# A change to a kernel

A Trainium2 kernel in Tile for eight cores. Each change is traced through the code before it is run; then its result is given, and at the end why.

## The reference

~~~python
import numpy as np
import jax
import jax.numpy as jnp
def _softmax(x, axis=-1):
    return jax.nn.softmax(x, axis=axis)
def _gelu(x):
    return jax.nn.gelu(x, approximate=True)
def _silu(x):
    return jax.nn.silu(x)
def _sigmoid(x):
    return jax.nn.sigmoid(x)
def _layernorm(x, axis=-1, eps=1e-5):
    m = jnp.mean(x, axis=axis, keepdims=True)
    v = jnp.var(x, axis=axis, keepdims=True)
    return (x - m) / jnp.sqrt(v + eps)
def _scatter_add(tgt, idx, src, axis=0):
    return tgt.at[idx].add(src)
def _segment_sum(src, seg, n):
    return jax.ops.segment_sum(src, seg, n)
kernel_name = 'mk_conv_seq_d1_conv_nchw128_649724'
def setup_float32(seed: int = 0):
    np.random.seed(seed)
    _w = jnp.asarray
    def _rec_inputs():
        import jax
        import jax.numpy as jnp
        _gk = jax.random.key(0)
        x = -0.0003482 + 1 * jax.random.normal(jax.random.fold_in(_gk, 1), (16, 128, 96, 96), jnp.float32)
        return x
    x = _rec_inputs()
    def _L0_conv_setup():
        import jax, jax.numpy as jnp
        import numpy as np
        from jax import lax
        B, C, H, W = (16, 128, 96, 96)
        HEADS = 8
        HEAD_DIM = C // HEADS
        HID = 4 * C
        EPS = 1e-05
        def _layernorm(x, w, b):
            mu = jnp.mean(x, axis=-1, keepdims=True)
            var = jnp.mean(jnp.square(x - mu), axis=-1, keepdims=True)
            return (x - mu) / jnp.sqrt(var + EPS) * w + b
        def _l2norm(x):
            n = jnp.sqrt(jnp.sum(jnp.square(x), axis=-1, keepdims=True))
            return x / jnp.maximum(n, 1e-12)
        def _attention(xn, wq, wk, wv, wp):
            b, h, w, c = xn.shape
            q = xn @ wq.T
            k = xn @ wk.T
            v = xn @ wv.T
            def split(t):
                return t.reshape(b, h * w, HEADS, HEAD_DIM).transpose(0, 2, 3, 1)
            q, k, v = (split(q), split(k), split(v))
            q = _l2norm(q)
            k = _l2norm(k)
            scale = HEAD_DIM ** (-0.5)
            attn = jnp.einsum('bhcn,bhdn->bhcd', q, k) * scale
            attn = jax.nn.softmax(attn, axis=-1)
            out = jnp.einsum('bhcd,bhdn->bhcn', attn, v)
            out = out.transpose(0, 3, 1, 2).reshape(b, h, w, c)
            return out @ wp.T
        def _ffn(xn_nchw, w_in, w_dw, w_out):
            h1 = jnp.einsum('bchw,oc->bohw', xn_nchw, w_in[:, :, 0, 0])
            h2 = lax.conv_general_dilated(h1, w_dw, window_strides=(1, 1), padding=((1, 1), (1, 1)), dimension_numbers=('NCHW', 'OIHW', 'NCHW'), feature_group_count=HID)
            h3 = jax.nn.gelu(h2, approximate=False)
            return jnp.einsum('bchw,oc->bohw', h3, w_out[:, :, 0, 0])
        key = jax.random.key(0)
        ks = jax.random.split(key, 12)
        def lin(k, o, i):
            return (jax.random.normal(k, (o, i), jnp.float32) / np.sqrt(i)).astype(jnp.float32)
        return {'x': jax.random.normal(ks[0], (B, C, H, W), jnp.float32), 'ln1_w': jnp.ones((C,), jnp.float32), 'ln1_b': jnp.zeros((C,), jnp.float32), 'wq': lin(ks[1], C, C), 'wk': lin(ks[2], C, C), 'wv': lin(ks[3], C, C), 'wp': lin(ks[4], C, C), 'ln2_w': jnp.ones((C,), jnp.float32), 'ln2_b': jnp.zeros((C,), jnp.float32), 'w_in': (jax.random.normal(ks[5], (HID, C, 1, 1), jnp.float32) / np.sqrt(C)).astype(jnp.float32), 'w_dw': (jax.random.normal(ks[6], (HID, 1, 3, 3), jnp.float32) / 3.0).astype(jnp.float32), 'w_out': (jax.random.normal(ks[7], (C, HID, 1, 1), jnp.float32) / np.sqrt(HID)).astype(jnp.float32)}
    _L0_conv_all = _L0_conv_setup()
    _L0_conv_in = {k: v for k, v in _L0_conv_all.items() if k in ('ln1_w', 'ln1_b', 'wq', 'wk', 'wv', 'wp', 'ln2_w', 'ln2_b', 'w_in', 'w_dw', 'w_out', )}
    del _L0_conv_all
    return {
        "x": x,
        "L0_conv_ln1_w": _L0_conv_in["ln1_w"],
        "L0_conv_ln1_b": _L0_conv_in["ln1_b"],
        "L0_conv_wq": _L0_conv_in["wq"],
        "L0_conv_wk": _L0_conv_in["wk"],
        "L0_conv_wv": _L0_conv_in["wv"],
        "L0_conv_wp": _L0_conv_in["wp"],
        "L0_conv_ln2_w": _L0_conv_in["ln2_w"],
        "L0_conv_ln2_b": _L0_conv_in["ln2_b"],
        "L0_conv_w_in": _L0_conv_in["w_in"],
        "L0_conv_w_dw": _L0_conv_in["w_dw"],
        "L0_conv_w_out": _L0_conv_in["w_out"],
    }
def reference_float32(x, L0_conv_ln1_w, L0_conv_ln1_b, L0_conv_wq, L0_conv_wk, L0_conv_wv, L0_conv_wp, L0_conv_ln2_w, L0_conv_ln2_b, L0_conv_w_in, L0_conv_w_dw, L0_conv_w_out):
    import jax
    import jax.numpy as jnp
    def _L0_conv_ref(x, ln1_w, ln1_b, wq, wk, wv, wp, ln2_w, ln2_b, w_in, w_dw, w_out):
        import jax, jax.numpy as jnp
        import numpy as np
        from jax import lax
        B, C, H, W = (16, 128, 96, 96)
        HEADS = 8
        HEAD_DIM = C // HEADS
        HID = 4 * C
        EPS = 1e-05
        def _layernorm(x, w, b):
            mu = jnp.mean(x, axis=-1, keepdims=True)
            var = jnp.mean(jnp.square(x - mu), axis=-1, keepdims=True)
            return (x - mu) / jnp.sqrt(var + EPS) * w + b
        def _l2norm(x):
            n = jnp.sqrt(jnp.sum(jnp.square(x), axis=-1, keepdims=True))
            return x / jnp.maximum(n, 1e-12)
        def _attention(xn, wq, wk, wv, wp):
            b, h, w, c = xn.shape
            q = xn @ wq.T
            k = xn @ wk.T
            v = xn @ wv.T
            def split(t):
                return t.reshape(b, h * w, HEADS, HEAD_DIM).transpose(0, 2, 3, 1)
            q, k, v = (split(q), split(k), split(v))
            q = _l2norm(q)
            k = _l2norm(k)
            scale = HEAD_DIM ** (-0.5)
            attn = jnp.einsum('bhcn,bhdn->bhcd', q, k) * scale
            attn = jax.nn.softmax(attn, axis=-1)
            out = jnp.einsum('bhcd,bhdn->bhcn', attn, v)
            out = out.transpose(0, 3, 1, 2).reshape(b, h, w, c)
            return out @ wp.T
        def _ffn(xn_nchw, w_in, w_dw, w_out):
            h1 = jnp.einsum('bchw,oc->bohw', xn_nchw, w_in[:, :, 0, 0])
            h2 = lax.conv_general_dilated(h1, w_dw, window_strides=(1, 1), padding=((1, 1), (1, 1)), dimension_numbers=('NCHW', 'OIHW', 'NCHW'), feature_group_count=HID)
            h3 = jax.nn.gelu(h2, approximate=False)
            return jnp.einsum('bchw,oc->bohw', h3, w_out[:, :, 0, 0])
        x_hwc = x.transpose(0, 2, 3, 1)
        xn1 = _layernorm(x_hwc, ln1_w, ln1_b)
        attn_out = _attention(xn1, wq, wk, wv, wp)
        x = x + attn_out.transpose(0, 3, 1, 2)
        x_hwc = x.transpose(0, 2, 3, 1)
        xn2 = _layernorm(x_hwc, ln2_w, ln2_b).transpose(0, 3, 1, 2)
        x = x + _ffn(xn2, w_in, w_dw, w_out)
        return x
    def _gn(v, G=32, eps=1e-5):
        B_, C_, H_, W_ = v.shape
        g = v.reshape(B_, G, C_ // G, H_, W_)
        m = jnp.mean(g, axis=(2, 3, 4), keepdims=True)
        s = jnp.var(g, axis=(2, 3, 4), keepdims=True)
        return ((g - m) / jnp.sqrt(s + eps)).reshape(v.shape)
    def _ln_c(v, eps=1e-6):
        m = jnp.mean(v, axis=1, keepdims=True)
        s = jnp.var(v, axis=1, keepdims=True)
        return (v - m) / jnp.sqrt(s + eps)
    def _ln_t(v, eps=1e-5):
        m = jnp.mean(v, axis=-1, keepdims=True)
        s = jnp.var(v, axis=-1, keepdims=True)
        return (v - m) / jnp.sqrt(s + eps)
    def _to_tokens(v):
        B_, C_, H_, W_ = v.shape
        return v.reshape(B_, C_, H_ * W_).transpose(0, 2, 1)
    def _from_tokens(t, like):
        B_, C_, H_, W_ = like.shape
        return t.transpose(0, 2, 1).reshape(B_, C_, H_, W_)
    x = _L0_conv_ref(x, L0_conv_ln1_w, L0_conv_ln1_b, L0_conv_wq, L0_conv_wk, L0_conv_wv, L0_conv_wp, L0_conv_ln2_w, L0_conv_ln2_b, L0_conv_w_in, L0_conv_w_dw, L0_conv_w_out)
    return x
def setup_inputs():
    return {k: jnp.asarray(v).astype(jnp.bfloat16) for k, v in setup_float32(0).items()}
def reference(**inputs):
    out = reference_float32(**{k: v.astype(jnp.float32) for k, v in inputs.items()})
    return jax.tree.map(lambda v: v.astype(jnp.bfloat16), out)
~~~

## The kernel

This version passes the check below. Lines that stand in the diff are not repeated here, as marked.

~~~python
import concourse.bass as bass
import concourse.tile as tile
from concourse import mybir
from concourse.libnrt import PhysicalAddress, logical_to_physical_core_id
from concourse.kernels.custom_comms.operand import get_peer_info
F32 = mybir.dt.float32
BF = mybir.dt.bfloat16
H16 = mybir.dt.float16
I32 = mybir.dt.int32
ALU = mybir.AluOpType
ACTF = mybir.ActivationFunctionType
ENG = mybir.EngineType
AX = mybir.AxisListType
C, H, W = 128, 96, 96
NT = H * W
IMGS = 2
NCH = 6
CR = H // NCH
CT = CR * W
HT = 384
TT = CT // 128
NB = 4
VW = 100
EPS = 1e-5
P = "L0_conv_"
def input_shard_spec():
    return {"x": (("core_a", "core_b", "hbm"), None, None, None)}
def kernel(tc, ins, outs):
    nc = tc.nc
# ... lines 30 to 35 stand in the diff
        const = ctx.enter_context(tc.tile_pool(name="const", bufs=1))
        work = ctx.enter_context(tc.tile_pool(name="work", bufs=2))
        psum = ctx.enter_context(tc.tile_pool(name="psum", bufs=2, space=bass.MemoryType.PSUM))
        def pair(dt=F32):
            w = 512 if dt == F32 else 1024
# ... lines 41 to 47 stand in the diff
            for k in range(NCH):
                SP.dma_start(out=xs[i][:, k * CT:(k + 1) * CT], in_=xi[:, k * CT:(k + 1) * CT])
        def load(name, ap, shape, dt=BF):
            t = const.tile(shape, dt, name=name)
            S.dma_start(out=t[:], in_=ap)
            return t
        wqkv = const.tile([128, 4, 128], BF, name="wqkv")
        for n, key in enumerate(("wq", "wk", "wv", "wp")):
            S.dma_start(out=wqkv[:, n, :], in_=ins[P + key][:, :])
        w_in = load("w_in", ins[P + "w_in"].rearrange("(b o) i p q -> o b (i p q)", b=NB), [128, NB, 128])
        w_dw = load("w_dw", ins[P + "w_dw"].rearrange("(b o) i y z -> o b (i y) z", b=NB), [128, NB, 3, 3])
        w_out = load("w_out", ins[P + "w_out"].rearrange("o i p q -> o (i p q)"), [128, 512])
        lnp_b = const.tile([128, 4], BF, name="lnp_b")
        for n, key in enumerate(("ln1_w", "ln1_b", "ln2_w", "ln2_b")):
            S.dma_start(out=lnp_b[:, n:n + 1], in_=ins[P + key].rearrange("(c o) -> c o", o=1))
        ident = const.tile([128, 128], BF, name="ident")
        identf = const.tile([128, 128], F32, name="identf")
        identh = const.tile([128, 128], H16, name="identh")
        G.memset(identf[:], 0.0)
        G.affine_select(out=identf[:], in_=identf[:], compare_op=ALU.not_equal, fill=1.0, base=0,
                        pattern=[[-1, 128]], channel_multiplier=1)
        cmat = const.tile([128, 128], BF, name="cmat")
        V.tensor_scalar(out=cmat[:], in0=identf[:], scalar1=-1.0 / 128, scalar2=None, op0=ALU.add)
        V.tensor_copy(out=ident[:], in_=identf[:])
        V.tensor_copy(out=identh[:], in_=identf[:])
        onesd = const.tile([128, 1], BF, name="onesd")
        V.memset(onesd[:], 1.0 / 128)
        onesf = const.tile([128, 1], F32, name="onesf")
        V.memset(onesf[:], 1.0)
        nhalf = const.tile([128, TT], F32, name="nhalf")
        G.memset(nhalf[:], -0.5)
        mask = const.tile([128, 8, 16], F32, name="mask")
        G.memset(mask[:], 0.0)
        G.affine_select(out=mask[:], in_=mask[:], compare_op=ALU.is_ge, fill=-1e30, base=0,
                        pattern=[[-16, 8], [0, 16]], channel_multiplier=1)
        G.affine_select(out=mask[:], in_=mask[:], compare_op=ALU.is_ge, fill=-1e30, base=15,
                        pattern=[[16, 8], [0, 16]], channel_multiplier=-1)
# ... lines 85 to 92 stand in the diff
                    o = (2 * p + h) * HT
# ... lines 94 to 100 stand in the diff
            ve = work.tile([128, TT], F32, name="ve", bufs=3)
            V.tensor_scalar(out=ve[:], in0=vp[:, 0:TT], scalar1=EPS, scalar2=None, op0=ALU.add)
            r = work.tile([128, TT], F32, name="r", bufs=3)
            if first:
                S.activation(r[:], ve[:], ACTF.Sqrt)
                V.reciprocal(ve[:], r[:])
                r = ve
            else:
# ... lines 109 to 116 stand in the diff
                    for t in range(3):
                        PE.matmul(ps[:, h, t * 128:(t + 1) * 128], lhsT=R[:, (2 * p + h) * 3 + t, :],
                                  rhs=ident[:], start=True, stop=True)
                sl = slice(2 * p * HT, 2 * (p + 1) * HT)
                V.tensor_tensor(out=dst[:, sl].rearrange("c (h t) -> c h t", h=2),
                                in0=xc[:, sl].rearrange("c (h t) -> c h t", h=2),
                                in1=ps[:, :, 0:HT], op=ALU.mult)
        zb = [const.tile([128, H + 2, W], BF, name=f"z{i}") for i in range(IMGS)]
        for i in range(IMGS):
            G.memset(zb[i][:, 0, :], 0.0)
# ... lines 127 to 149 stand in the diff
        aw = {}
        def attn_weights():
            tp = pair(BF)
            for n in range(4):
                PE.transpose(tp[:, 0, n * 128:(n + 1) * 128], wqkv[:, n, :], ident[:])
            wT = work.tile([128, 2, 128], F32, name="wqkT", tag="pr", bufs=1)
            V.tensor_copy(out=wT[:], in_=tp[:, 0, 0:256].rearrange("p (a b) -> p a b", a=2))
            wpT = const.tile([128, 128], F32, name="wpT")
            V.tensor_copy(out=wpT[:], in_=tp[:, 0, 384:512])
            wvf = const.tile([128, 128], F32, name="wvf")
            V.tensor_copy(out=wvf[:], in_=wqkv[:, 2, :])
            aT = const.tile([128, 256], F32, name="aT")
            V.tensor_scalar(out=aT[:], in0=wT[:].rearrange("p a b -> p (a b)"), scalar1=ln1w, scalar2=None, op0=ALU.mult)
            bp = one()
            PE.matmul(bp[0:1, 0:256], lhsT=ln1b, rhs=wT[:].rearrange("p a b -> p (a b)"), start=True, stop=True)
            brow = const.tile([1, 256], F32, name="brow")
            V.tensor_copy(out=brow[:], in_=bp[0:1, 0:256])
            aw.update(wpT=wpT, wvf=wvf, aT=aT, brow=brow)
        mts = {}
        def attention(i):
            aT, brow, wpT, wvf = (aw[n] for n in ("aT", "brow", "wpT", "wvf"))
            gs = work.tile([128, 129], F32, name="gs", bufs=1)
            V.tensor_copy(out=gs[:], in_=gps[i][:, 0:129])
            ps = one()
# ... lines 174 to 184 stand in the diff
            V.scalar_tensor_tensor(out=qk0[:], in0=brow[:], scalar=float(NT), in1=ps[0:1, 0:256], op0=ALU.mult, op1=ALU.add)
            pr = work.tile([128, 256], F32, name="pr", tag="pr", bufs=1)
# ... lines 187 to 192 stand in the diff
                PE.matmul(ps[:, n:n + 1], lhsT=pr0[:, n * 128:(n + 1) * 128], rhs=onesf[0:1, :], start=False, stop=True)
            n2 = work.tile([128, 2], F32, name="n2", bufs=1)
            V.tensor_scalar(out=n2[:], in0=ps[:, 0:2], scalar1=1e-24, scalar2=None, op0=ALU.max)
            rn = work.tile([128, 2], F32, name="rn", bufs=1)
# ... lines 197 to 207 stand in the diff
            V.scalar_tensor_tensor(out=lg[:], in0=ps[:, 0:128], scalar=rq[:], in1=mask[:].rearrange("p a b -> p (a b)"),
                                   op0=ALU.mult, op1=ALU.add)
            mx = work.tile([128, 1], F32, name="mx", bufs=1)
            V.tensor_reduce(out=mx[:], in_=lg[:], axis=AX.X, op=ALU.max, negate=True)
            ex = work.tile([128, 128], F32, name="ex", bufs=1)
            sm = work.tile([128, 1], F32, name="sm", bufs=1)
            S.activation(ex[:], lg[:], ACTF.Exp, bias=mx[:], accum_out=sm[:])
            rs = work.tile([128, 1], F32, name="rs", bufs=1)
# ... lines 216 to 236 stand in the diff
            wf = const.tile([128, NB, 3, 3], F32, name="wf")
            V.tensor_copy(out=wf[:], in_=w_dw[:])
            u = const.tile([128, NB, 6, 3], F32, name="u")
            g0, g1, g2 = (wf[:, :, n, :] for n in range(3))
            t = const.tile([128, NB, 3], F32, name="ut")
            def ts(o, i0, s):
                V.tensor_scalar(out=o, in0=i0, scalar1=s, scalar2=None, op0=ALU.mult)
            def stt(o, i0, s, i1):
                V.scalar_tensor_tensor(out=o, in0=i0, scalar=s, in1=i1, op0=ALU.mult, op1=ALU.add)
            ts(u[:, :, 0, :], g0, 0.25)
            V.tensor_tensor(out=t[:], in0=g0, in1=g2, op=ALU.add)
            ts(t[:], t[:], -1.0 / 6)
            stt(u[:, :, 1, :], g1, -1.0 / 6, t[:])
            stt(u[:, :, 2, :], g1, 1.0 / 6, t[:])
            t2 = const.tile([128, NB, 3], F32, name="ut2")
            ts(t2[:], g0, 1.0 / 24)
            stt(t2[:], g2, 1.0 / 6, t2[:])
            stt(u[:, :, 3, :], g1, 1.0 / 12, t2[:])
            stt(u[:, :, 4, :], g1, -1.0 / 12, t2[:])
            V.tensor_copy(out=u[:, :, 5, :], in_=g2)
            for b in range(NB):
                wu = work.tile([128, 18, 128], H16, name="wu", tag="h3", bufs=2)
                G.tensor_tensor(out=wu[:], in0=w_in[:, b, :].unsqueeze(1).to_broadcast([128, 18, 128]),
                                in1=u[:, b, :, :].rearrange("p a b -> p (a b)").unsqueeze(2).to_broadcast([128, 18, 128]),
                                op=ALU.mult)
                for g in range(3):
                    ps = pair(H16)
                    for n in range(6):
# ... lines 265 to 278 stand in the diff
                    o = (2 * p + h) * HT
# ... lines 280 to 300 stand in the diff
            Dv = D[:].rearrange("c i t w -> c t i w")
            V.tensor_tensor(out=Dv, in0=z[:, r0 + 2:r0 + 18, :].rearrange("c (t i) w -> c t i w", i=4),
                            in1=z[:, r0:r0 + 16, :].rearrange("c (t i) w -> c t i w", i=4), op=ALU.subtract)
            D4 = work.tile([128, 2, 4, W], H16, name="D4", tag="h768", bufs=2)
            V.tensor_scalar(out=D4[:], in0=D[:, 0:2], scalar1=4.0, scalar2=None, op0=ALU.mult)
            for n, j in enumerate((0, 5)):
                V.tensor_tensor(out=vo(j), in0=D[:, 2 + n], in1=D4[:, n], op=ALU.subtract)
            D2 = work.tile([128, 4, W], H16, name="D2", bufs=1)
            V.tensor_scalar(out=D2[:], in0=D[:, 1], scalar1=2.0, scalar2=None, op0=ALU.mult)
            G.tensor_tensor(out=vo(3), in0=D[:, 2], in1=D2[:], op=ALU.add)
# ... lines 311 to 432 stand in the diff
~~~

## The check

Each version is built for the chip and then run in the instruction-level simulator with its race detector on. The run must end, and the outputs must be finite and agree with the reference within bounds. A version can fail by a data race, a semaphore race, a deadlock, NaN or inf, wrong values, a read of memory that it has not written, or a refusal by the build. The simulator fills memory that was never written with NaN and refuses most reads of bytes that still belong to an earlier tile. Tile gives a tile its slot at its first write; tiles of one tag take their slots in the order in which the code first writes them, while other ready work may be reordered; a deadlock over slots is found when the kernel is built.

## Change 1, to the kernel above

~~~diff
--- before.py
+++ after.py
@@ -30,6 +30,7 @@
     x, out = ins["x"], outs[0]
     V, S, G, PE, SP = nc.vector, nc.scalar, nc.gpsimd, nc.tensor, nc.sync
     NK = IMGS * NCH
+    chunks = [(i, k) for i in range(IMGS) for k in range(NCH)]
     recv = nc.dram_tensor("recv", [NK, 7, 128, CT], BF)
     import contextlib
     with contextlib.ExitStack() as ctx:
@@ -41,7 +42,7 @@
             return psum.tile([128, 2, w], dt, name="pair", tag="pair", bufs=3)
         def one(dt=F32):
             w = 512 if dt == F32 else 1024
-            return psum.tile([128, w], dt, name="one", tag="one", bufs=2)
+            return psum.tile([128, w], dt, name="one", tag="one", bufs=1)
         xs = [const.tile([128, NT], BF, name=f"x{i}") for i in range(IMGS)]
         for i in range(IMGS):
             xi = x[i].rearrange("c h w -> c (h w)")
@@ -85,8 +86,9 @@
         lnp = const.tile([128, 4], F32, name="lnp")
         V.tensor_copy(out=lnp[:], in_=lnp_b[:])
         ln1w, ln1b, ln2w, ln2b = (lnp[:, n:n + 1] for n in range(4))
-        def ln_stats(src, first):
-            xc = work.tile([128, CT], BF, name="xc", bufs=2)
+        st_ = {}
+        def ln_center(key, src, first):
+            xc = work.tile([128, CT], BF, name="xc", bufs=3)
             for p in range(2):
                 ps = pair()
                 for h in range(2):
@@ -94,7 +96,13 @@
                     PE.matmul(ps[:, h, 0:HT], lhsT=cmat[:], rhs=src[:, o:o + HT], start=True, stop=True)
                 S.copy(xc[:, 2 * p * HT:2 * (p + 1) * HT].rearrange("c (h t) -> c h t", h=2), ps[:, :, 0:HT])
             sq = work.tile([128, CT], BF, name="sq", bufs=2)
-            (V if first else G).tensor_tensor(out=sq[:], in0=xc[:], in1=xc[:], op=ALU.mult)
+            if first:
+                V.tensor_tensor(out=sq[:], in0=xc[:], in1=xc[:], op=ALU.mult)
+            else:
+                S.activation(sq[:], xc[:], ACTF.Square)
+            st_[key] = [xc, sq]
+        def ln_rstd(key, first):
+            xc, sq = st_[key]
             vp = one()
             for j in range(TT):
                 PE.matmul(vp[:, j:j + 1], lhsT=sq[:, j * 128:(j + 1) * 128], rhs=onesd[:], start=True, stop=True)
@@ -109,8 +117,9 @@
                 G.tensor_tensor(out=r[:], in0=ve[:], in1=nhalf[:], op=ALU.pow)
             R = work.tile([128, TT, 128], BF, name="R", bufs=2)
             G.tensor_copy(out=R[:], in_=r[:].unsqueeze(2).to_broadcast([128, TT, 128]))
-            return xc, R
-        def ln_apply(xc, R, dst):
+            st_[key] = [xc, R]
+        def ln_apply(key, dst):
+            xc, R = st_.pop(key)
             for p in range(2):
                 ps = pair()
                 for h in range(2):
@@ -127,23 +136,30 @@
             G.memset(zb[i][:, H + 1, :], 0.0)
         def zrows(i, k):
             return zb[i][:, 1 + k * CR:1 + (k + 1) * CR, :].rearrange("c h w -> c (h w)")
+        def xcols(i, k):
+            return xs[i][:, k * CT:(k + 1) * CT]
         XW = 132
-        xTs = [const.tile([128, TT, XW], BF, name=f"xT{n}") for n in range(2)]
-        for t in xTs:
-            G.memset(t[:, :, 128:129], 1.0)
-        gps = {}
-        def p1_chunk(i, k):
-            xc, R = ln_stats(xs[i][:, k * CT:(k + 1) * CT], True)
-            zz = zrows(i, k)
-            ln_apply(xc, R, zz)
+        gps, xTs = {}, {}
+        def p1_a(n):
+            ln_center(n, xcols(*chunks[n]), True)
+        def p1_b(n):
+            ln_rstd(n, True)
+        def p1_c(n):
+            ln_apply(n, zrows(*chunks[n]))
+        def p1_d(n):
+            zz = zrows(*chunks[n])
             ps = pair(BF)
             for j in range(TT):
                 PE.transpose(ps[:, j // 6, (j % 6) * 128:(j % 6 + 1) * 128], zz[:, j * 128:(j + 1) * 128], ident[:])
-            xT = xTs[(i * NCH + k) % 2]
+            xT = xTs[n] = work.tile([128, TT, XW], BF, name="xT", tag="Sm", bufs=2)
+            G.memset(xT[:, :, 128:129], 1.0)
             S.copy(xT[:, :, 0:128].rearrange("p (a b) c -> p a b c", a=2),
                    ps[:, :, 0:768].rearrange("p a (b c) -> p a b c", c=128))
+        def p1_e(n):
+            i, k = chunks[n]
+            xT = xTs.pop(n)
             if k == 0:
-                gps[i] = one()
+                gps[i] = psum.tile([128, 512], F32, name="gram", tag="gram", bufs=1)
             for j in range(TT):
                 PE.matmul(gps[i][:, 0:129], lhsT=xT[:, j, 0:128], rhs=xT[:, j, 0:129],
                           start=k == 0 and j == 0, stop=k == NCH - 1 and j == TT - 1)
@@ -174,11 +190,13 @@
             PE.matmul(ps[0:1, 0:128], lhsT=gs[:, 128:129], rhs=identf[:], start=True, stop=True)
             srow = work.tile([1, 128], F32, name="srow", bufs=1)
             V.tensor_copy(out=srow[:], in_=ps[0:1, 0:128])
+            yield
             ps = one()
             PE.matmul(ps[:, 0:256], lhsT=gs[:, 0:128], rhs=aT[:], start=True, stop=False)
             PE.matmul(ps[:, 0:256], lhsT=srow[:], rhs=brow[:], start=False, stop=True)
             qk = work.tile([128, 256], F32, name="qk", bufs=1)
             V.tensor_copy(out=qk[:], in_=ps[:, 0:256])
+            yield
             ps = one()
             PE.matmul(ps[0:1, 0:256], lhsT=gs[:, 128:129], rhs=aT[:], start=True, stop=True)
             qk0 = work.tile([1, 256], F32, name="qk0", bufs=1)
@@ -187,6 +205,7 @@
             V.tensor_tensor(out=pr[:], in0=qk[:], in1=aT[:], op=ALU.mult)
             pr0 = work.tile([1, 256], F32, name="pr0", bufs=1)
             V.tensor_tensor(out=pr0[:], in0=qk0[:], in1=brow[:], op=ALU.mult)
+            yield
             ps = one()
             for n in range(2):
                 PE.matmul(ps[:, n:n + 1], lhsT=pr[:, n * 128:(n + 1) * 128], rhs=onesf[:], start=True, stop=False)
@@ -197,11 +216,13 @@
             G.tensor_tensor(out=rn[:], in0=n2[:], in1=nhalf[:, 0:2], op=ALU.pow)
             rq = work.tile([128, 1], F32, name="rq", bufs=1)
             V.tensor_scalar(out=rq[:], in0=rn[:, 0:1], scalar1=0.25, scalar2=None, op0=ALU.mult)
+            yield
             ps = one()
             PE.matmul(ps[:, 0:128], lhsT=qk[:, 128:256], rhs=aT[:, 0:128], start=True, stop=False)
             PE.matmul(ps[:, 0:128], lhsT=qk0[:, 128:256], rhs=brow[:, 0:128], start=False, stop=True)
             st = work.tile([128, 128], F32, name="st", tag="st", bufs=1)
             V.tensor_scalar(out=st[:], in0=ps[:, 0:128], scalar1=rn[:, 1:2], scalar2=None, op0=ALU.mult)
+            yield
             ps = one()
             PE.matmul(ps[:, 0:128], lhsT=st[:], rhs=identf[:], start=True, stop=True)
             lg = work.tile([128, 128], F32, name="lg", tag="lg", bufs=1)
@@ -216,21 +237,25 @@
             V.reciprocal(rs[:], sm[:])
             at = work.tile([128, 128], F32, name="at", tag="lg", bufs=1)
             V.tensor_scalar(out=at[:], in0=ex[:], scalar1=rs[:], scalar2=None, op0=ALU.mult)
+            yield
             ps = one()
             PE.matmul(ps[:, 0:128], lhsT=at[:], rhs=wpT[:], start=True, stop=True)
             t1 = work.tile([128, 128], F32, name="t1", tag="st", bufs=1)
             V.tensor_copy(out=t1[:], in_=ps[:, 0:128])
+            yield
             ps = one()
             PE.matmul(ps[:, 0:128], lhsT=wvf[:], rhs=t1[:], start=True, stop=True)
             mf = work.tile([128, 128], F32, name="mf", bufs=1)
             V.tensor_copy(out=mf[:], in_=ps[:, 0:128])
             mt = const.tile([128, 128], BF, name=f"mt{i}")
             V.tensor_scalar(out=mt[:], in0=ps[:, 0:128], scalar1=ln1w, scalar2=None, op0=ALU.mult)
+            yield
             ps = one()
             PE.matmul(ps[:, 0:1], lhsT=mf[:], rhs=ln1b, start=True, stop=True)
             cst = const.tile([128, 1], F32, name=f"cst{i}")
             V.tensor_copy(out=cst[:], in_=ps[:, 0:1])
             mts[i] = (mt, cst)
+            yield
         UT = const.tile([128, NB, 18, 128], H16, name="UT")
         woT = const.tile([128, NB, 128], BF, name="woT")
         def ffn_weights():
@@ -265,14 +290,15 @@
                         PE.transpose(ps[:, n // 3, (n % 3) * 128:(n % 3 + 1) * 128], wu[:, g * 6 + n, :], identh[:])
                     S.copy(UT[:, b, g * 6:(g + 1) * 6, :].rearrange("p (a b) c -> p a b c", a=2),
                            ps[:, :, 0:384].rearrange("p a (b c) -> p a b c", c=128))
+                    yield
             tp = one(BF)
             for b in range(NB):
                 PE.transpose(tp[:, b * 128:(b + 1) * 128], w_out[:, b * 128:(b + 1) * 128], ident[:])
             V.tensor_copy(out=woT[:].rearrange("p a b -> p (a b)"), in_=tp[:, 0:512])
-        def p2_chunk(i, k):
+        def p2_a(n):
+            i, k = chunks[n]
             mt, cst = mts[i]
-            zz = zrows(i, k)
-            xk = xs[i][:, k * CT:(k + 1) * CT]
+            zz, xk = zrows(i, k), xcols(i, k)
             for p in range(2):
                 ps = pair()
                 for h in range(2):
@@ -280,21 +306,25 @@
                     PE.matmul(ps[:, h, 0:HT], lhsT=mt[:], rhs=zz[:, o:o + HT], start=True, stop=True)
                 xv = xk[:, 2 * p * HT:2 * (p + 1) * HT].rearrange("c (h t) -> c h t", h=2)
                 V.scalar_tensor_tensor(out=xv, in0=ps[:, :, 0:HT], scalar=cst[:], in1=xv, op0=ALU.add, op1=ALU.add)
-            xc, R = ln_stats(xk, False)
-            return lambda: (
-                ln_apply(xc, R, zz),
-                G.tensor_scalar(out=zz, in0=zz, scalar1=ln2w, scalar2=ln2b, op0=ALU.mult, op1=ALU.add),
-            )
+        def p2_b(n):
+            ln_center(("2", n), xcols(*chunks[n]), False)
+        def p2_c(n):
+            ln_rstd(("2", n), False)
+        def p2_d(n):
+            zz = zrows(*chunks[n])
+            ln_apply(("2", n), zz)
+            G.tensor_scalar(out=zz, in0=zz, scalar1=ln2w, scalar2=ln2b, op0=ALU.mult, op1=ALU.add)
         Vt = [const.tile([128, 6, 4, VW], H16, name=f"V{n}") for n in range(2)]
         for t in Vt:
             G.memset(t[:, :, :, 0:2], 0.0)
             G.memset(t[:, :, :, 98:100], 0.0)
-        def v_chunk(i, k):
-            vt = Vt[(i * NCH + k) % 2]
+        def v_chunk(n):
+            i, k = chunks[n]
+            vt = Vt[n % 2]
             z = zb[i]
             r0 = k * CR
-            def rows(lo, n):
-                return z[:, r0 + lo:r0 + lo + 16, :].rearrange("c (t i) w -> c i t w", i=4)[:, 0:n]
+            def bass_rows(ap):
+                return ap[:, 0:13:4, :]
             def vo(j):
                 return vt[:, j, :, 2:98]
             D = work.tile([128, 4, 4, W], H16, name="D", bufs=1)
@@ -311,122 +341,128 @@
             G.tensor_tensor(out=vo(4), in0=D[:, 2], in1=D2[:], op=ALU.subtract)
             z4 = work.tile([128, 2, 4, W], H16, name="z4", tag="h768", bufs=2)
             fe = work.tile([128, 2, 4, W], H16, name="fe", bufs=1)
-            for n in range(2):
-                zlo = z[:, r0 + 1 + n:r0 + 1 + n + 16, :].rearrange("c (t i) w -> c i t w", i=4)[:, 0]
-                V.tensor_scalar(out=z4[:, n], in0=zlo, scalar1=4.0, scalar2=None, op0=ALU.mult)
-                if n == 0:
-                    zhi = z[:, r0 + 2:r0 + 18, :].rearrange("c (t i) w -> c i t w", i=4)[:, 1]
-                else:
-                    zhi = z[:, r0 + 2:r0 + 18, :].rearrange("c (t i) w -> c i t w", i=4)[:, 2]
-                V.tensor_tensor(out=fe[:, n], in0=zhi, in1=z4[:, n], op=ALU.subtract)
+            for e in range(2):
+                lo = z[:, r0 + 1 + e:r0 + 1 + e + 13, :]
+                zlo = bass_rows(lo)
+                zhi = bass_rows(z[:, r0 + 3 + e:r0 + 3 + e + 13, :])
+                V.tensor_scalar(out=z4[:, e], in0=zlo, scalar1=4.0, scalar2=None, op0=ALU.mult)
+                V.tensor_tensor(out=fe[:, e], in0=zhi, in1=z4[:, e], op=ALU.subtract)
             G.tensor_tensor(out=vo(1), in0=fe[:, 1], in1=fe[:, 0], op=ALU.add)
             G.tensor_tensor(out=vo(2), in0=fe[:, 1], in1=fe[:, 0], op=ALU.subtract)
-        h3s = {}
-        def unit(i, k, b):
-            n = i * NCH + k
+        h3s, sms = {}, {}
+        def unit(n, b):
             if b == 0:
-                h3s[n] = work.tile([128, NB, CT], BF, name="h3", tag="h3", bufs=2)
-            vt = Vt[n % 2]
-            Sm = work.tile([128, 6, HT], H16, name="Sm", bufs=2)
-            for js, dst in (((1, 2), Sm[:, 0:4].rearrange("c (a b) t -> c a b t", b=2)[:, :, 0]),
-                            ((3, 4), Sm[:, 0:4].rearrange("c (a b) t -> c a b t", b=2)[:, :, 1]),
-                            ((0, 5), Sm[:, 4:6])):
+                h3s[n] = work.tile([128, 4, NB, HT], BF, name="h3", tag="h3", bufs=2)
+            if b % 2 == 0:
+                sms[n] = work.tile([128, 6, 2, HT], H16, name="Sm", tag="Sm", bufs=2)
+            vt, Sm = Vt[n % 2], sms[n]
+            low = Sm[:, 0:4].rearrange("c (a e) b t -> c a e b t", e=2)
+            for js, dst in (((1, 2), low[:, :, 0, b % 2]), ((3, 4), low[:, :, 1, b % 2]), ((5, 0), Sm[:, 4:6, b % 2])):
                 ps = pair()
                 for h, j in enumerate(js):
                     for dx in range(3):
                         PE.matmul(ps[:, h, 0:HT], lhsT=UT[:, b, j * 3 + dx, :], rhs=vt[:, j, :, 1 + dx:97 + dx],
                                   start=dx == 0, stop=dx == 2)
                 S.copy(dst, ps[:, :, 0:HT])
-            ac = work.tile([128, 2, HT], H16, name="ac", bufs=2)
-            bd = work.tile([128, 2, HT], H16, name="bd", bufs=2)
-            V.tensor_tensor(out=ac[:], in0=Sm[:, 0:2], in1=Sm[:, 2:4], op=ALU.add)
-            (G if b % 2 else V).tensor_tensor(out=bd[:], in0=Sm[:, 0:2], in1=Sm[:, 2:4], op=ALU.subtract)
-            T = work.tile([128, 2, HT], H16, name="T", bufs=2)
-            V.tensor_tensor(out=T[:, 0], in0=ac[:, 0], in1=ac[:, 1], op=ALU.add)
-            V.scalar_tensor_tensor(out=T[:, 1], in0=bd[:, 1], scalar=8.0, in1=bd[:, 0], op0=ALU.mult, op1=ALU.add)
-            Y = work.tile([128, 4, 4, W], H16, name="Y", bufs=2)
-            def yv(q):
-                return Y[:, :, q, :]
-            def s3(ap):
-                return ap.rearrange("c (t w) -> c t w", w=W)
-            V.tensor_tensor(out=yv(0), in0=s3(T[:, 0]), in1=s3(Sm[:, 4]), op=ALU.add)
-            V.tensor_tensor(out=yv(3), in0=s3(T[:, 1]), in1=s3(Sm[:, 5]), op=ALU.add)
-            V.scalar_tensor_tensor(out=yv(1), in0=s3(bd[:, 1]), scalar=2.0, in1=s3(bd[:, 0]), op0=ALU.mult, op1=ALU.add)
-            V.scalar_tensor_tensor(out=yv(2), in0=s3(ac[:, 1]), scalar=4.0, in1=s3(ac[:, 0]), op0=ALU.mult, op1=ALU.add)
-            S.activation(h3s[n][:, b, :], Y[:].rearrange("c t i w -> c (t i w)"), ACTF.Gelu)
-        osb = {}
-        def project(i, k):
-            n = i * NCH + k
+        def combine(n, s):
+            Sm = sms.pop(n)
+            Q = work.tile([128, 5, 2 * HT], H16, name="Q", bufs=2)
+            X = work.tile([128, 2, 2 * HT], H16, name="X", bufs=1)
+            M = Sm[:].rearrange("c s b t -> c s (b t)")
+            V.tensor_tensor(out=Q[:, 0:3:2], in0=M[:, 0:2], in1=M[:, 2:4], op=ALU.subtract)
+            V.tensor_tensor(out=Q[:, 1:5:3], in0=M[:, 0:2], in1=M[:, 2:4], op=ALU.add)
+            G.tensor_scalar(out=X[:, 0], in0=Q[:, 2], scalar1=2.0, scalar2=0.0, op0=ALU.mult, op1=ALU.add)
+            G.tensor_scalar(out=X[:, 1], in0=Q[:, 4], scalar1=4.0, scalar2=0.0, op0=ALU.mult, op1=ALU.add)
+            V.tensor_scalar(out=Q[:, 3], in0=Q[:, 2], scalar1=8.0, scalar2=None, op0=ALU.mult)
+            V.tensor_tensor(out=M[:, 2:4], in0=Q[:, 0:2], in1=Q[:, 3:5], op=ALU.add)
+            V.tensor_tensor(out=M[:, 4:6], in0=M[:, 2:4], in1=M[:, 4:6], op=ALU.add)
+            V.tensor_tensor(out=M[:, 0:2], in0=Q[:, 0:2], in1=X[:], op=ALU.add)
+            for e in range(2):
+                S.activation(h3s[n][:, 2 * e:2 * e + 2, 2 * s:2 * s + 2, :], Sm[:, 4 * e:4 * e + 2], ACTF.Gelu)
+        def project(n):
+            i, k = chunks[n]
             h3 = h3s.pop(n)
-            ob = work.tile([128, CT], BF, name="ob", bufs=3)
-            for q in range(3):
-                ps = one()
-                for b in range(NB):
-                    PE.matmul(ps[:, 0:512], lhsT=woT[:, b, :], rhs=h3[:, b, q * 512:(q + 1) * 512],
-                              start=b == 0, stop=b == NB - 1)
-                V.tensor_tensor(out=ob[:, q * 512:(q + 1) * 512], in0=ps[:, 0:512],
-                                in1=xs[i][:, k * CT + q * 512:k * CT + (q + 1) * 512], op=ALU.add)
-            osb[n] = ob
+            xr = xcols(i, k).rearrange("c (t i w) -> c i t w", i=4, w=W)
+            for slots, rows in (((0, 1), slice(1, 3)), ((3, 2), slice(0, 4, 3))):
+                ps = pair()
+                for h, q in enumerate(slots):
+                    for b in range(NB):
+                        PE.matmul(ps[:, h, 0:HT], lhsT=woT[:, b, :], rhs=h3[:, q, b, :], start=b == 0, stop=b == NB - 1)
+                V.tensor_tensor(out=xr[:, rows], in0=ps[:, :, 0:HT].rearrange("c a (t w) -> c a t w", w=W),
+                                in1=xr[:, rows], op=ALU.add)
         outv = out.rearrange("n c h w -> n c (h w)")
-        def send(cc, i, k):
-            n = i * NCH + k
-            ob = osb.pop(n)
-            cols = slice(k * CT, (k + 1) * CT)
-            SP.dma_start(out=outv[i, :, cols], in_=ob[:])
+        def peer_of(arm, rank):
+            return PhysicalAddress.from_phys(
+                logical_to_physical_core_id(arm.logical - arm.logical % 8 + rank, arm.node_id_4), node_id=arm.node_id_4)
+        def send(cc, n):
+            i, k = chunks[n]
+            ob = xcols(i, k)
+            SP.dma_start(out=outv[i, :, k * CT:(k + 1) * CT], in_=ob)
             for arm in tc.SwitchCoreId([ENG.Pool]):
                 rank = arm.logical % 8
                 if rank:
-                    root = PhysicalAddress.from_phys(
-                        logical_to_physical_core_id(arm.logical - rank, arm.node_id_4), node_id=arm.node_id_4)
-                    peer = get_peer_info(arm.pa, root)
-                    cc.remote_dma(recv[n, rank - 1], ob[:], remote_sem=cc.sems[n], pid=peer.peer_pid,
+                    peer = get_peer_info(arm.pa, peer_of(arm, 0))
+                    cc.remote_dma(recv[n, rank - 1], ob, remote_sem=cc.sems[n], pid=peer.peer_pid,
                                   routing_id=peer.peer_routing_id, dma_engine_mask=peer.peer_dma_mask)
                 elif n == 0:
-                    cc.wait_entry_barrier(synchronizes=[ob[:]])
+                    cc.wait_entry_barrier(synchronizes=[ob])
         def collect(cc, ns):
             for arm in tc.SwitchCoreId([ENG.Pool, ENG.SP]):
                 if arm.logical % 8 == 0:
                     for n in ns:
-                        i, k = divmod(n, NCH)
-                        total = 0
-                        for r in range(1, 8):
-                            src = PhysicalAddress.from_phys(
-                                logical_to_physical_core_id(arm.logical + r, arm.node_id_4), node_id=arm.node_id_4)
-                            total += get_peer_info(src, arm.pa).peer_dma_mask.bit_count()
+                        i, k = chunks[n]
+                        total = sum(get_peer_info(peer_of(arm, r), arm.pa).peer_dma_mask.bit_count() for r in range(1, 8))
                         cc.wait_inc(cc.sems[n], total, acquire=[recv[n]])
                         dst = outv.rearrange("(r a) c t -> a r c t", a=IMGS)[i, 1:8, :, k * CT:(k + 1) * CT]
                         SP.dma_start(out=dst, in_=recv[n])
-        for k in range(NCH):
-            p1_chunk(0, k)
-            if k == 1:
+        def run(gen, steps):
+            for _ in range(steps):
+                if next(gen, gen) is gen:
+                    return
+        weights = ffn_weights()
+        att = [attention(0), attention(1)]
+        for t in range(NK + 6):
+            if t == 2:
                 attn_weights()
-            if k == 2:
-                ffn_weights()
-        attention(0)
-        for k in range(NCH):
-            p1_chunk(1, k)
-        chunks = [(i, k) for i in range(IMGS) for k in range(NCH)]
-        p2_chunk(0, 0)()
-        p2_chunk(0, 1)()
-        v_chunk(0, 0)
-        attention(1)
+            for d, stage in ((4, p1_e), (3, p1_d), (2, p1_c), (1, p1_b), (0, p1_a)):
+                if 0 <= t - d < NK:
+                    stage(t - d)
+                if t >= NCH + 4:
+                    run(att[0], 1)
+                if t >= 2:
+                    run(weights, 1)
+            if t >= 13:
+                for d, stage in ((3, p2_d), (2, p2_c), (1, p2_b), (0, p2_a)):
+                    if 0 <= t - 13 - d < 3:
+                        stage(t - 13 - d)
+        run(weights, 99)
+        v_chunk(0)
         with tc.collective(replica_groups=[list(range(8))], shared_outs=[recv[:]], sems=NK) as cc:
-            for n, (i, k) in enumerate(chunks):
-                fin = None
-                for b in range(NB):
-                    unit(i, k, b)
-                    if b == 0:
-                        if n + 2 < NK:
-                            fin = p2_chunk(*chunks[n + 2])
-                        if n > 0:
-                            project(*chunks[n - 1])
-                            send(cc, *chunks[n - 1])
-                    if b == 1 and fin:
-                        fin()
-                    if b == 2 and n + 1 < NK:
-                        v_chunk(*chunks[n + 1])
-                if n >= 2:
-                    pass
-            project(*chunks[-1])
-            send(cc, *chunks[-1])
-            collect(cc, range(NK))
+            for n in range(NK):
+                ahead = n + 3
+                if ahead - 1 < NK:
+                    p2_d(ahead - 1)
+                run(att[1], 3)
+                unit(n, 0)
+                run(att[1], 3)
+                if ahead < NK:
+                    p2_a(ahead)
+                unit(n, 1)
+                combine(n, 0)
+                if n > 0:
+                    project(n - 1)
+                    send(cc, n - 1)
+                    if n > 2:
+                        collect(cc, [n - 3])
+                unit(n, 2)
+                if ahead < NK:
+                    p2_b(ahead)
+                if n + 1 < NK:
+                    v_chunk(n + 1)
+                unit(n, 3)
+                if ahead < NK:
+                    p2_c(ahead)
+                combine(n, 1)
+            project(NK - 1)
+            send(cc, NK - 1)
+            collect(cc, [NK - 3, NK - 2, NK - 1])
~~~

### Trace

1. Hunks in order.
- `chunks` list added.
- `one` goes from 2 to 1 slot.
- `ln_stats` is split into `ln_center`/`ln_rstd`, which pass their tiles on to `ln_apply` through dict `st_`. `xc` has 3 slots, and the second LN squares on ScalarE.
- Phase 1 is split into `p1_a`..`p1_e`. `xT` moves to tag "Sm" (2 slots). The Gram sum gets PSUM tag "gram" (1 slot).
- `attention` and `ffn_weights` become generators.
- `p2_chunk` is split into `p2_a`..`p2_d`. `v_chunk` row slices are rewritten.
- `Sm` is now `[128,6,2,HT]`. `combine` with `Q`, `X` replaces ac/bd/T/Y. `h3` is now `[128,4,NB,HT]`.
- `project` writes into `xs`, and `ob` is gone. `send` ships `xcols`, and `collect` is interleaved.
- The driver loop is rewritten.

2. PSUM banks. `pair` is 2×2048 B, so 2 banks × 3 slots = 6; `one` 1; `gram` 1. The total is 8 of 8, so it fits. The accumulating `gps` no longer shares a tag with short-lived tiles.

3. Does `one` with a single slot stall on itself? In each attention step `ps` is read (`srow`, `qk`, `qk0`, `n2`, `st`, `lg`, `t1`, `mf`/`mt`, `cst`) before the next `ps = one()`. `vp` is consumed by `ve`, `bp` by `brow`, the weights' `tp` by `woT`. No printed step needs two live `one` tiles, and none crosses a `yield`. Closed.

4. Does "gram" with one slot deadlock? At t=10, d=4 calls `p1_e(6)`, whose k==0 makes `gps[1]` and writes it with matmuls. Only after that call does `run(att[0], 1)` trace `V.tensor_copy(out=gs[:], in_=gps[i][:, 0:129])`, the last read of `gps[0]`. So the first write of the second tile precedes, in the text, the last read of the first. The slot is given at first write and waits for that copy. The copy needs only the matmuls of `p1_e(0..5)` and the free `gs` slot; it depends on nothing of `p1_e(6)`. Other ready work may be reordered, so VectorE takes the copy and the slot frees. There is no cycle. The copy being in the very first generator step also means nothing else stands in front of it.

5. Space. Removed: `xTs` 6336 B, ac/bd/T 9216, Y 6144, ob 9216. Added: xc 3072, Sm growth 9216, Q 15360, X 3072. Net is 30720 − 30912 = −192 B. `h3` stays 12288 B, and `xT` (3168 B) fits the 9216 B Sm slot.

6. Phase 1 pipeline. t=0: a(0). t=1: b(0), a(1). t=2: c(0), b(1), a(2). t=3: d(0). t=4: e(0) before d(1). The last is e(11) at t=15, inside `range(18)`. Live `xc`: at most 3, `sq` at most 2, `R` at most 2. `xT`: e(n) precedes d(n+1) within a trip, so 2 slots suffice. Are unwritten `xT` columns read? The copy fills 0:128, the memset fills 128, and the reads reach 0:129 only. Columns 129–131 stay unread.

7. Generators. `attn_weights` runs at t=2, before t=10. att[0] gets five runs at t=10 and four more reach the ninth yield at t=11, so `mts[0]` exists before `p2_a(0)` at t=13. att[1]: n=0 gives 6 steps, n=1 three more. `mts[1]` is set before `p2_a(6)` at n=3. `run(weights, 99)` ends `UT` and `woT` before `unit(0,0)`. The `wu` tiles of tag "h3" are finished then too.

8. Phase 2. `p2_d(0)` at t=16, `p2_d(1)` at t=17, `p2_d(2)` at n=0. `v_chunk(0)` reads rows 0..17, and row 17 belongs to chunk 1, done at t=17. `v_chunk(n+1)` at trip n needs chunk n+2, done by `p2_d(ahead-1)` at the head of that trip. Last: n=10 builds `v_chunk(11)`, with p2_d(11) done at n=9.

9. `v_chunk` slices. `bass_rows(lo)` takes rows r0+1+e+{0,4,8,12}; the old `zlo` was r0+1+n+4t. `zhi` is r0+3+e+4t, and the old ones were r0+3 and r0+4. The top bound is 80+4+13=97 ≤ 98. Equal.

10. The transform. `low[:, :, 0]` are slots 0, 2 = m1, m2; `low[:, :, 1]` are 1, 3 = m3, m4; slots 4, 5 = m5, m0. Q0=m1−m2, Q2=m3−m4, Q1=m1+m2, Q4=m3+m4, X=(2Q2, 4Q4), Q3=8Q2. `M[:, 2:4]` = (Q0+Q3, Q1+Q4). Adding `M[:, 4:6]` gives (y3, y0), and `M[:, 0:2]` = (y1, y2). GELU stores q=0..3 as y1, y2, y3, y0. `project` maps slots (0,1) to rows 1,2 and (3,2) to rows 0,3. That is the right output order. Powers of two keep fp16 scaling exact.

11. Is every element of `Sm` written before `combine`? Units 0 and 1 fill b%2 = 0 and 1 for all six slots; units 2 and 3 fill the next tile. `h3[n]` is first written in `combine(n,0)` while `h3[n-1]` waits for `project(n-1)`: two slots, two live. Good.

12. Operand legality. The new GpSimd operands (`X`, `Q`, `xT`) are in SBUF; the Trainium skill's PSUM page bars GpSimd from PSUM, and none is there. Each `project` add has one PSUM input. `Square` on ScalarE is an ordinary function. `tensor_tensor` in place on `M[:, 4:6]` and `xr` uses identical patterns, and the skill's Vector page gives it no two-port mode, so the half-split hazard is absent.

13. `send`/`collect`. The source is `xs` chunk n−1, final after `project(n-1)`; later `p2_a` and `project` touch other columns. Could a DMA still read while something overwrites it? No later writer exists. `collect` is called with 0..8 at n=3..11, then 9, 10, 11: each semaphore once, with unchanged totals. Rank 0 waits for chunk n−3 after its own send of n−1, with its entry barrier already passed at chunk 0. In the printed code peers wait on rank 0 nowhere else, so no cross-core cycle shows. Internals of `cc` are not shown.

14. Forecast: no fault found. The riskiest new access is the `gps[1]` write on the single "gram" slot, closed by the independent `gs` copy. Second is the interleaved `collect`, closed by one semaphore per chunk. The version is expected to pass.

Verdict before the run: it passes the check (chance of passing: 79 in 100).

### Result

The version passed the check.

## Why change 1 passed

A near version gave wrong values:

~~~text
AssertionError: relative error 3.841594e-02 > 2e-2
assert 0.03841594104266848 < 0.02
~~~

From that version to this one:

~~~diff
--- before.py
+++ after.py
@@ -441,5 +441,5 @@
             for n in range(NK):
                 ahead = n + 3
-                if n > 0 and ahead - 1 < NK:
+                if ahead - 1 < NK:
                     p2_d(ahead - 1)
                 run(att[1], 3)
~~~

The scheduling skew is the weak place. `for t in range(NK + 6)` ends at t=17, and `stage(t - 13 - d)` with d=3 reaches `p2_d` for chunks 0 and 1 only. Chunk 2 has had `p2_a`, `p2_b` and `p2_c` by then (t=15, 16, 17), but its `p2_d` would fall at t=18. The main loop supplies it: at n=0, `ahead - 1` is 2, and `if ahead - 1 < NK:` runs `p2_d(2)` before `v_chunk(1)`, which reads one row of chunk 2.

The near version adds `n > 0 and`, so `p2_d(2)` is never traced: n=1 goes on to chunk 3. Chunk 2 of `zb[0]` then keeps what `p1_c` wrote, the first normalisation, and never gets the second one or `ln2w`, `ln2b`. Those bytes are written and finite, so neither NaN nor a stale read shows. The residual in `xs` is right, because `p2_a(2)` ran; only the feed-forward input of that chunk, and the halo rows its neighbours read, is wrong. That fits the message: `relative error 3.841594e-02 > 2e-2`, finite and modest.

The deciding rule comes from the code: every chunk must pass all four stages before `v_chunk` reads its rows.

On a chip. No chip run of this version is shown, and a pass in the simulator leaves that open.

The trace in hindsight. Step 8 decided it: "`p2_d(2)` at n=0" is exactly the call the near version loses.

Step 7 is false in "`run(weights, 99)` ends `UT` and `woT`": 4×3 yields make 13 steps, and five runs a trip from t=2 finish them in trip t=4, so that call finds an exhausted generator.

Step 13 is loose in "Rank 0 waits for chunk n−3": `cc.wait_inc` executes nothing by default; the wait falls on the later read of `recv[n]` by `SP.dma_start`, and what stands behind that read on SP waits with it.

The byte sums, the slices and the transform recount correctly. Step 3's "printed" leaves nothing out, since every attention line stands in the kernel or in the diff; step 13 leaves `cc` open. The pass settles the one-slot "gram" order at the build, and the interleaved `collect` in the simulator.

To carry over. When a loop is turned into a staged pipeline whose prologue hands over to a main loop, list for each chunk the trip that runs each stage, and check the chunks at the hand-over against their first reader, since a skipped in-place stage leaves finite older values behind.
